# A change to a kernel

A Trainium2 kernel in Tile. Each change is traced through the code before it is run; then its result is given, and at the end why.

## The inputs

From the reference program:

~~~python
kernel_name = 'mk_gnn_resnorm_d1_gnn_r8_6c7342'
_drawn_inputs = setup_inputs
def setup_inputs(seed: int=0):
    np.random.seed(seed)
    _w = jnp.asarray
    def _rec_inputs():
        import jax
        import jax.numpy as jnp
        _gk = jax.random.key(seed)
        x = -0.0005121 + 1.001 * jax.random.normal(jax.random.fold_in(_gk, 1), (12500, 64), jnp.float32)
        _s = jax.random.randint(jax.random.fold_in(_gk, 2), (100000,), 0, 12500, jnp.int32)
        _d = jax.random.randint(jax.random.fold_in(_gk, 3), (100000,), 0, 12500, jnp.int32)
        _loop = jnp.arange(12500, dtype=jnp.int32)
        src = jnp.concatenate([_s, _d, _loop])
        dst = jnp.concatenate([_d, _s, _loop])
        _o = jnp.argsort(dst, stable=True)
        src = src[_o]
        dst = dst[_o]
        edge_attr_32 = 0.000216709 + 1.00012 * jax.random.normal(jax.random.fold_in(_gk, 12), (212500, 32), jnp.float32)
        return (x, src, dst, edge_attr_32)
    x, src, dst, edge_attr_32 = _rec_inputs()
    def _L0_gnn_setup():
        import jax, jax.numpy as jnp
        import numpy as np
        N_NODES = 6250
        N_EDGES = 100000
        D_NODE = 64
        D_EDGE = 32
        D_HID = 128
        def _mlp(x, W1, b1, W2, b2):
            return jax.nn.relu(x @ W1 + b1) @ W2 + b2
        key = jax.random.key(seed)
        ks = jax.random.split(key, 12)
        inp = {'nodes': jax.random.normal(ks[0], (N_NODES, D_NODE), dtype=jnp.float32), 'row': jax.random.randint(ks[1], (N_EDGES,), 0, N_NODES, dtype=jnp.int32), 'col': jax.random.randint(ks[2], (N_EDGES,), 0, N_NODES, dtype=jnp.int32), 'edge_features': jax.random.normal(ks[3], (N_EDGES, D_EDGE), dtype=jnp.float32)}
        d_in_msg = 2 * D_NODE + D_EDGE
        inp['mW1'] = jax.random.normal(ks[4], (d_in_msg, D_HID), dtype=jnp.float32) / np.sqrt(d_in_msg)
        inp['mb1'] = jnp.zeros((D_HID,), dtype=jnp.float32)
        inp['mW2'] = jax.random.normal(ks[5], (D_HID, D_NODE), dtype=jnp.float32) / np.sqrt(D_HID)
        inp['mb2'] = jnp.zeros((D_NODE,), dtype=jnp.float32)
        d_in_upd = 2 * D_NODE
        inp['uW1'] = jax.random.normal(ks[6], (d_in_upd, D_HID), dtype=jnp.float32) / np.sqrt(d_in_upd)
        inp['ub1'] = jnp.zeros((D_HID,), dtype=jnp.float32)
        inp['uW2'] = jax.random.normal(ks[7], (D_HID, D_NODE), dtype=jnp.float32) / np.sqrt(D_HID)
        inp['ub2'] = jnp.zeros((D_NODE,), dtype=jnp.float32)
        return inp
    _L0_gnn_all = _L0_gnn_setup()
    _L0_gnn_in = {k: v for k, v in _L0_gnn_all.items() if k in ('mW1', 'mb1', 'mW2', 'mb2', 'uW1', 'ub1', 'uW2', 'ub2')}
    del _L0_gnn_all
    return {'x': x, 'src': src, 'dst': dst, 'edge_attr_32': edge_attr_32, 'L0_gnn_mW1': _L0_gnn_in['mW1'], 'L0_gnn_mb1': _L0_gnn_in['mb1'], 'L0_gnn_mW2': _L0_gnn_in['mW2'], 'L0_gnn_mb2': _L0_gnn_in['mb2'], 'L0_gnn_uW1': _L0_gnn_in['uW1'], 'L0_gnn_ub1': _L0_gnn_in['ub1'], 'L0_gnn_uW2': _L0_gnn_in['uW2'], 'L0_gnn_ub2': _L0_gnn_in['ub2']}
def setup_inputs(seed=0):
    import zlib
    import numpy as np
    out = dict(_drawn_inputs(seed))
    spreads = {'L0_gnn_mb1': (0.0, 0.1),
     'L0_gnn_mb2': (0.0, 0.1),
     'L0_gnn_ub1': (0.0, 0.437),
     'L0_gnn_ub2': (0.0, 0.358)}
    factors = {}
    for name, (base, spread) in spreads.items():
        noise = np.random.default_rng([zlib.crc32(name.encode()), seed]).standard_normal(out[name].shape)
        drawn = base * np.exp(spread * noise) if base else spread * noise
        out[name] = jnp.asarray(drawn.astype(out[name].dtype))
    for name, factor in factors.items():
        out[name] = (out[name] * factor).astype(out[name].dtype)
    return out
~~~

## The kernel

This version passes the check below.

~~~python
from contextlib import ExitStack
import numpy as np
import concourse.bass as bass
import concourse.tile as tile
from concourse import mybir
from concourse.masks import make_identity
from concourse._compat import with_exitstack
F32 = mybir.dt.float32
BF16 = mybir.dt.bfloat16
I32 = mybir.dt.int32
U8 = mybir.dt.uint8
AF = mybir.ActivationFunctionType
ALU = mybir.AluOpType
ET = mybir.EngineType
PSUM = bass.MemoryType.PSUM
DRAM = bass.MemoryType.DRAM
P = 128
N = 12500
E = 212500
D = 64
DE = 32
H = 128
EPS = 1e-5
W = 32
TG = 3
GE = TG * P
G = (E + GE - 1) // GE
SB = 4
AHEAD = 16
RING = AHEAD + 4
BLOCKS = 3
NW = 2 * SB
COUNT = 96
NH = 3
NT = (E + P - 1) // P
NP = N + 44
CH = 512
NEAR_NODES = 1024
BITS = 16
LIMITS = (0, 12, 18)
SHORT = 10
LEAD = 6
TIMES = 4
BEGIN = 18
CHECKED = 8
VCOLS = (12, 8)
ACOLS = (12, 12)
COLS = sum(VCOLS + ACOLS)
SPAN = 8
def tiles_of(g):
    n = min(GE, E - g * GE)
    return [min(P, n - j * P) for j in range((n + P - 1) // P)]
def plan():
    import math
    def least(g):
        q = min(1.0, g * GE / E)
        return g * GE * N / E - 6.0 * math.sqrt((E - N) * q * (1 - q)) * N / E - 6
    chunks, b = [], 0
    for e in [c * CH for c in range(1, N // CH + 1)] + [N]:
        n = e - b
        chunks.append((b, *((P, n // P) if n % P == 0 else (n // 2, 2)),
                       next((g for g in range(G) if least(g) >= e), G)))
        b = e
    return chunks
PLAN = plan()
TABLE = [(b, min(4, (NP - b) // P)) for b in range(0, NP, CH)]
FIRST_FREE = 6 + len(TABLE) - 1
COPIED = []
while BEGIN - (-P * (len(COPIED) + 1) // COLS) < G - SHORT:
    COPIED.append(BEGIN - (-P * (len(COPIED) + 1) // COLS))
class Own:
    def __init__(self, nc, ctx):
        def on(name, *shape, of=nc.sbuf_tensor):
            return ctx.enter_context(of(name, list(shape), F32)).ap()
        self.s = [on(f"own_s{i}", P, TG, D + W) for i in range(RING)]
        self.st = [on(f"own_st{i}", P, SB * GE) for i in range(BLOCKS)]
        self.wm = [on(f"own_wm{i}", P, H) for i in range(NW)]
        self.h = [on(f"own_h{i}", P, TG, H) for i in range(NH)]
        self.ident = on("own_ident", P, P)
        self.one = on("own_one", P, 1)
        self.at = (nc.sbuf_base + 31) // 32 * 32
        self.xc = on("own_xc", P, NP)
        self.agg = on("own_agg", P, NP)
        self.ps = [[on(f"own_ps{i}{k}", P, 512, of=nc.psum_tensor) for k in range(3)]
                   for i in range(2)]
@with_exitstack
def ordered(ctx: ExitStack, tc: tile.TileContext, a, own, ok):
    nc = tc.nc
    x, out = a["x"], a["out"]
    const = ctx.enter_context(tc.tile_pool(name="const", bufs=1))
    dram = ctx.enter_context(tc.tile_pool(name="dram", bufs=1, space=DRAM))
    rowp = ctx.enter_context(tc.tile_pool(name="rows", bufs=2))
    iop = ctx.enter_context(tc.tile_pool(name="iota_ps", bufs=1, space=PSUM))
    ups = ctx.enter_context(tc.tile_pool(name="upd_ps", bufs=1, space=PSUM))
    ixp = ctx.enter_context(tc.tile_pool(name="index", bufs=2))
    early = ctx.enter_context(ExitStack())
    temp = early.enter_context(tc.tile_pool(name="temp", bufs=1))
    ident, wm = own.ident, own.wm
    xc, agg = own.xc, own.agg
    xc_bytes = xc.bitcast(U8)
    src_sb = const.tile([P, NT], I32, name="src_sb")
    first = 16 * TG
    nc.sync.dma_start(src_sb[:, :first], a["src"][:, :first])
    loads, places_by, copy_by, relu_by, sums_by, wm_by, turn_by = ({} for _ in range(7))
    efs_by, hidden_by = {}, {}
    columned = set(COPIED)
    def after(first, *others):
        tc.declare_no_dep(first.ins, group="quiet", reason="waits for the last of a step")
        for i in others:
            tc.add_manual_dep(
                first.ins, i.ins.name,
                mybir.DependencyInfo(mybir.DependencyClass.Sync, mybir.DependencyReason.DATA),
                reason="the kernel's own rings",
            )
        return first
    before = {}
    def ordered_by_steps(i):
        engine = i.ins.engine
        tc.declare_no_dep(i.ins, group="features", keep=before.get(engine, []),
                          reason="TensorE's step has read what the last turn of the ring wrote")
        tc.add_to_no_dep_group("features", i.ins)
        before[engine] = [i.ins]
        return i
    def gather(g):
        s = own.s[g % RING]
        loads[g] = [
            nc.gpsimd.indirect_dma_start(
                out=s[:p, j, :D], out_offset=None, in_=x[:, :],
                in_offset=bass.IndirectOffsetOnAxis(
                    ap=src_sb[:p, g * TG + j : g * TG + j + 1], axis=0),
            )
            for j, p in enumerate(tiles_of(g)) if j or g not in columned
        ]
        for i in loads[g]:
            after(i, *([turn_by[g - RING]] if g >= RING else []))
    iota_i = const.tile([P, W], F32, name="iota_i")
    nc.gpsimd.iota(iota_i, pattern=[[1, W]], base=0, channel_multiplier=0,
                   allow_small_or_imprecise_dtypes=True)
    ident_t = const.tile([P, P], F32, name="ident_t")
    make_identity(nc, ident_t)
    for g in range(AHEAD):
        gather(g)
    ones = const.tile([P, P], F32, name="ones")
    nc.vector.memset(ones, 1.0)
    eps = const.tile([P, 1], F32, name="eps")
    nc.vector.memset(eps, EPS)
    zero = const.tile([P, NP // P], F32, name="zero")
    nc.vector.memset(zero, 0.0)
    nc.vector.tensor_copy(ident, ident_t)
    nc.vector.memset(own.one, 1.0)
    iota = iop.tile([P, W], F32, name="iota")
    nc.vector.tensor_copy(iota, iota_i)
    nc.vector.memset(xc[:, N:], 0.0)
    first_i = temp.tile([P, G], I32, name="first_i")
    nc.sync.dma_start(first_i, a["firsts"].to_broadcast([P, G]))
    dlc_i = temp.tile([P, G * TG], I32, name="dlc_i")
    nc.sync.dma_start(dlc_i, a["dst_cols"])
    def rest(n0, n1):
        nc.scalar.activation(xc[D : D + W, n0:n1],
                             ident[D : D + W, D : D + 1].to_broadcast([W, n1 - n0]), AF.Copy)
    nc.sync.dma_start(xc[COUNT : COUNT + 1, :].rearrange("o (p n) -> o p n", p=P), zero)
    w1b = const.tile([D + 1, H], F32, name="w1b")
    nc.scalar.dma_start(w1b[:D, :], a["mW1"][D : 2 * D, :])
    nc.scalar.dma_start(w1b[D :, :], a["mb1"][None, :])
    nc.scalar.dma_start(xc[:D, :NEAR_NODES], a["xT"][:, :NEAR_NODES])
    rest(0, NEAR_NODES)
    wm_loads = [
        [nc.sync.dma_start(t[:D, :], a["mW1"][:D, :]),
         nc.sync.dma_start(t[D + W :, :], a["mW1"][2 * D :, :])] for t in wm
    ]
    def bit(k):
        nodes = [NEAR_NODES + (N - NEAR_NODES) * i // BITS for i in (k, k + 1)]
        tiles = [first + (NT - first) * i // BITS for i in (k, k + 1)]
        nc.sync.dma_start(src_sb[:, slice(*tiles)], a["src"][:, slice(*tiles)])
        nc.sync.dma_start(xc[:D, slice(*nodes)], a["xT"][:, slice(*nodes)])
    halves = [(0, G // 2), (G // 2, G)]
    firsts_f = [own.ps[0][k][:, : g1 - g0] for k, (g0, g1) in enumerate(halves)]
    for f, (g0, g1) in zip(firsts_f, halves):
        nc.vector.tensor_copy(f, first_i[:, g0:g1])
    high = temp.tile([1, G], F32, name="high")
    nc.vector.memset(high, float(N - 1))
    for g0, g1 in zip(LIMITS, [*LIMITS[1:], FIRST_FREE]):
        nc.vector.memset(high[:, g0:g1], float(CH * (1 + max(1, g0 - 6)) - W))
    start_f = temp.tile([1, G], F32, name="start_f")
    for f, (g0, g1) in zip(firsts_f, halves):
        nc.vector.tensor_scalar(start_f[:, g0:g1], f[0:1, :], 0.0, None, ALU.max)
    nc.vector.tensor_tensor(start_f, start_f, high, ALU.min)
    start_i = const.tile([1, G], I32, name="start_i")
    nc.vector.tensor_copy(start_i, start_f)
    dlc = const.tile([P, G * TG], F32, name="dlc")
    nc.vector.tensor_copy(dlc, dlc_i)
    for f, (g0, g1) in zip(firsts_f, halves):
        part = dlc[:, g0 * TG : g1 * TG].rearrange("p (g j) -> p g j", j=TG)
        nc.vector.tensor_tensor(
            part, part, f.unsqueeze(2).to_broadcast([P, g1 - g0, TG]), ALU.subtract)
    w2t = const.tile([D, H], F32, name="w2t")
    nc.scalar.dma_start(w2t, a["mW2T"])
    b2 = const.tile([D, 1], F32, name="b2")
    nc.scalar.dma_start(b2, a["mb2"][:, None])
    u1s = const.tile([D, H], F32, name="u1s")
    nc.scalar.dma_start(u1s, a["uW1"][D:, :])
    ux = const.tile([COUNT + 1, H], F32, name="ux")
    nc.vector.memset(ux, 0.0)
    nc.scalar.dma_start(ux[:D, :], a["uW1"][:D, :])
    nc.scalar.dma_start(ux[D : D + 1, :], a["ub1"][None, :])
    u2 = const.tile([H, D], F32, name="u2")
    nc.scalar.dma_start(u2, a["uW2"])
    same = const.tile([D + 1, D], F32, name="same")
    nc.vector.tensor_copy(same[:D], ident_t[:D, :D])
    nc.scalar.dma_start(same[D :, :], a["ub2"][None, :])
    nc.scalar.activation(agg.rearrange("p (a b) -> p a b", a=P),
                         zero.unsqueeze(1).to_broadcast([P, P, NP // P]), AF.Copy)
    rest(NEAR_NODES, NP)
    wc = const.tile([H, H], F32, name="wc")
    starts, rows_at, indices, columns_by = {}, {}, {}, {}
    by_dst = dram.tile([NP, H], F32, name="by_dst")
    written = []
    up = None
    def combined():
        wps = ups.tile([H, CH], F32, name="u_ps").rearrange("p (n h) -> p n h", n=4)
        nc.tensor.matmul(wps[:, 0], w2t, u1s, start=True, stop=True)
        nc.tensor.matmul(wps[0:1, 1], b2, u1s, start=True, stop=True)
        nc.vector.tensor_copy(wc, wps[:, 0])
        nc.vector.tensor_copy(ux[COUNT : COUNT + 1, :], wps[0:1, 1])
    def ordered_edges():
        off = temp.tile([P, G * TG], F32, name="off")
        valid = temp.tile([P, 2], F32, name="valid")
        nc.vector.tensor_scalar(off, dlc, 0.0, 0.0, ALU.is_ge, ALU.add, accum_out=valid[:, 0:1])
        nc.vector.tensor_scalar(off, dlc, W - 1.0, 0.0, ALU.is_le, ALU.add, accum_out=valid[:, 1:2])
        low = temp.tile([1, G], F32, name="low")
        opens = [0, *(closes for *_, closes in PLAN)]
        for (base, *_), g0, g1 in zip([*PLAN, (N,)], opens, [*opens[1:], G]):
            if g0 < g1:
                nc.vector.memset(low[:, g0:g1], float(base))
        wrong = temp.tile([1, 2, G], F32, name="wrong")
        nwrong = temp.tile([1, 1], F32, name="nwrong")
        first_f = temp.tile([1, G], F32, name="first_f")
        nc.vector.tensor_copy(first_f, first_i[0:1, :])
        nc.vector.tensor_tensor(wrong[:, 0], first_f, low, ALU.is_lt)
        nc.vector.tensor_tensor(wrong[:, 1], first_f, high, ALU.is_gt)
        nc.vector.tensor_reduce(nwrong, wrong, mybir.AxisListType.XY, ALU.add)
        vps = ups.tile([H, CH], F32, name="u_ps")
        for i in range(2):
            nc.tensor.matmul(vps[0:1, 0:1], ones[:, 0:1], valid[:, i : i + 1], start=i == 0,
                             stop=i == 1)
        nv = temp.tile([1, 1], F32, name="nv")
        nc.vector.tensor_tensor(nv, vps[0:1, 0:1], nwrong, ALU.subtract)
        nc.vector.tensor_scalar(ok, nv, float(E + P * G * TG), None, ALU.is_equal)
    def inputs(b):
        if b * SB >= G:
            return
        c0, c1 = b * SB * GE, min(E, (b + 1) * SB * GE)
        efs_by[b] = nc.sync.dma_start(own.st[b % BLOCKS][D + W :, : c1 - c0], a["efT"][:, c0:c1])
        after(efs_by[b], *([hidden_by[(b - BLOCKS + 1) * SB - 1]] if b >= BLOCKS else []))
    def columns(g):
        t, c = own.st[g // SB % BLOCKS], (g % SB) * GE
        return t, c, sum(tiles_of(g))
    def places(b):
        g, n = b * SB, min(SB, G - b * SB)
        if n <= 0:
            return
        _, v = nc.values_load_multi_w_load_instructions(
            start_i[0:1, g : g + n], engines=[ET.DVE], min_val=0, max_val=N - 1,
            skip_runtime_bounds_check_because="they were clamped to the nodes on the chip",
        )
        for i in range(n):
            starts[g + i] = v[i]
    def projected(c):
        base, n = TABLE[c]
        ps = ups.tile([H, CH], F32, name="u_ps").rearrange("p (n h) -> p n h", n=4)
        for j in range(n):
            nc.tensor.matmul(ps[:, j], xc[: D + 1, base + j * P :][:, :P], w1b,
                             start=True, stop=True)
        t = rowp.tile([P, 4, H], F32, name="t")
        nc.scalar.activation(t[:, :n], ps[:, :n], AF.Copy)
        written.append(after(nc.sync.dma_start(
            by_dst[base : base + n * P, :].rearrange("(n p) h -> p n h", n=n), t[:, :n])))
    def window(g):
        if g >= G:
            return
        if g % SB == 0:
            n = min(SB, G - g)
            _, v = nc.values_load_multi_w_load_instructions(
                start_i[0:1, g : g + n], engines=[ET.SP], min_val=0, max_val=N - 1,
                skip_runtime_bounds_check_because="they were clamped to the nodes on the chip",
            )
            rows_at.update(zip(range(g, g + n), v))
        wm_by[g] = nc.sync.dma_start(wm[g % NW][D : D + W, :],
                                     by_dst[bass.ds(rows_at.pop(g), W), :])
        after(wm_by[g], *written, *([hidden_by[g - NW]] if g >= NW else []))
        written.clear()
    def onehot(g):
        if g >= G:
            return
        places_by[g] = nc.vector.tensor_tensor(
            own.s[g % RING][:, :, D:], iota.unsqueeze(1).to_broadcast([P, TG, W]),
            dlc[:, g * TG : (g + 1) * TG].unsqueeze(2).to_broadcast([P, TG, W]), ALU.is_equal,
        )
        after(places_by[g], *([sums_by[g - RING]] if g >= RING else []))
    def turn(g, ps):
        s = own.s[g % RING]
        xt = ps[0][: D + W, :GE]
        did = [
            nc.tensor.transpose(xt[:, j * P : j * P + p], s[:p, j, :], ident[:p, :p])
            for j, p in enumerate(tiles_of(g))
        ]
        def copy(step):
            t, c, n = columns(g)
            turn_by[g] = step
            whole = [(slice(D + W), slice(n))]
            apart = [(slice(D, D + W), slice(P)), (slice(D + W), slice(P, n))]
            copies = [
                ordered_by_steps(
                    after(nc.scalar.activation(t[r, c : c + n][:, m], xt[r, m], AF.Copy), step))
                for r, m in (apart if g in columned else whole)
            ]
            if g >= BLOCKS * SB:
                after(copies[0], hidden_by[g - BLOCKS * SB])
            copy_by[g] = copies
            return copies
        return did, [*loads.pop(g), places_by[g]], copy
    def hidden(g, ps):
        t, c, n = columns(g)
        sizes = tiles_of(g)
        pre = ps[1][:, : TG * H].rearrange("p (j h) -> p j h", h=H)
        did = [
            nc.tensor.matmul(pre[:p, j, :], t[:, c + j * P : c + j * P + p], wm[g % NW],
                             start=True, stop=True)
            for j, p in enumerate(sizes)
        ]
        needs = [*copy_by[g], *columns_by.get(g, {}).values(), wm_by[g], efs_by[g // SB],
                 *(wm_loads[g] if g < NW else ())]
        def relu(step):
            hidden_by[g] = step
            h = own.h[g % NH]
            if len(set(sizes)) == 1:
                relu_by[g] = [nc.vector.tensor_scalar(h, pre, 0.0, None, ALU.max)]
            else:
                relu_by[g] = [nc.vector.tensor_scalar(h[:p, j, :], pre[:p, j, :], 0.0, None, ALU.max)
                              for j, p in enumerate(sizes)]
            for i in relu_by[g]:
                after(i, step, *([sums_by[g - NH]] if g >= NH else []))
            return relu_by[g]
        return did, needs, relu
    def sums(g, ps):
        h, s = own.h[g % NH], own.s[g % RING]
        sizes = tiles_of(g)
        sg = ps[2][:, : TIMES * W].rearrange("p (t w) -> p t w", w=W)
        counted = ps[2][0:1, TIMES * W :][:, :W]
        did = []
        for j, p in enumerate(sizes):
            did.append(nc.tensor.matmul(
                sg, h[:p, j, :],
                s[:p, j, D:].unsqueeze(1).to_broadcast([p, TIMES, W]),
                start=j == 0, stop=j == len(sizes) - 1))
        for j, p in enumerate(sizes):
            did.append(nc.tensor.matmul(counted, own.one[:p], s[:p, j, D:],
                                        start=j == 0, stop=j == len(sizes) - 1))
        def add(step):
            sums_by[g] = step
            at = bass.ds(starts.pop(g), W)
            count = xc[COUNT : COUNT + 1, at]
            if between:
                between.pop()()
            a = after(nc.vector.tensor_tensor(agg[:, at], sg[:, 0, :], agg[:, at], ALU.add), step)
            return [a, after(nc.vector.tensor_tensor(count, counted, count, ALU.add), step)]
        return did, [*relu_by[g], *copy_by[g]], add
    def update(base, p, n):
        rows, q = slice(base, base + p * n), p * n
        def inner():
            u_ps = ups.tile([H, CH], F32, name="u_ps")
            nc.tensor.matmul(u_ps[:, :q], wc, agg[:, rows], start=True, stop=False)
            nc.tensor.matmul(u_ps[:, :q], ux, xc[: COUNT + 1, rows], start=False, stop=True)
            return u_ps
        def relu(u_ps):
            u = up.tile([H, CH], F32, name="u")
            nc.scalar.activation(u[:, :q], u_ps[:, :q], AF.Relu)
            return u
        def outer(u):
            y = ups.tile([H, CH], F32, name="u_ps")[:, : 4 * D].rearrange("p (n d) -> p n d", n=4)
            for k in range(n):
                at = k * p
                nc.tensor.matmul(y[:p, k], xc[: D + 1, base + at : base + at + p], same,
                                 start=True, stop=False)
                nc.tensor.matmul(y[:p, k], u[:, at : at + p], u2, start=False, stop=True)
            return y
        def stats(y):
            parts = up.tile([P, 4, nc.vector.BN_STATS_DIM], F32, name="stats")
            mv = up.tile([P, 4, nc.vector.BN_AGGR_DIM], F32, name="mv")
            for k in range(n):
                nc.vector.bn_stats(parts[:p, k], y[:p, k])
                nc.vector.bn_aggr(mv[:p, k], parts[:p, k])
            return y, mv
        def root(ym):
            y, mv = ym
            rstd = up.tile([P, 4], F32, name="rstd")
            nc.scalar.activation(rstd[:p, :n], mv[:p, :n, 1], AF.Sqrt, bias=eps[:p])
            return y, mv, rstd
        def scaled(ymr):
            y, mv, rstd = ymr
            nc.vector.reciprocal(rstd[:p, :n], rstd[:p, :n])
            o = up.tile([P, 4, D], F32, name="o")
            for k in range(n):
                nc.vector.tensor_scalar(
                    o[:p, k], y[:p, k], mv[:p, k, 0:1], rstd[:p, k : k + 1],
                    ALU.subtract, ALU.mult,
                )
            queue = nc.scalar if base + q == N else nc.sync
            queue.dma_start(out[rows, :].rearrange("(n p) d -> p n d", p=p), o[:p, :n])
        return [inner, relu, outer, stats, root, scaled]
    def indexes(i):
        n = min(SPAN * COLS, P * len(COPIED) - i * SPAN * COLS)
        if n > 0:
            indices[i] = ixp.tile([1, SPAN * COLS], I32, name="index")
            nc.sync.dma_start(indices[i][:, :n], a["src_copied"][:, i * SPAN * COLS :][:, :n])
    def addresses(i):
        if i in indices:
            t = indices[i][:, : min(SPAN * COLS, P * len(COPIED) - i * SPAN * COLS)]
            nc.vector.tensor_scalar(t, t, 4.0, float(own.at), ALU.mult, ALU.add)
    def registers(k, *parts):
        i, n = divmod(k - BEGIN, SPAN)
        if i < 0:
            return
        all_parts = [*((ET.DVE, c) for c in VCOLS), *((ET.Activation, c) for c in ACOLS)]
        for part in parts:
            engine, count = all_parts[part]
            c0 = (k - BEGIN) * COLS + sum(c for _, c in all_parts[:part])
            count = min(count, P * len(COPIED) - c0)
            if count <= 0:
                return
            b = c0 - i * SPAN * COLS
            _, v = nc.values_load_multi_w_load_instructions(
                indices[i][0:1, b : b + count], engines=[engine],
                min_val=own.at, max_val=own.at + 4 * (N - 1),
                skip_runtime_bounds_check_because="a source is one of the nodes",
            )
            held[part] = engine, c0, v
    def fetch(*parts):
        for part in parts:
            engine, c0, v = held.pop(part, (None, 0, ()))
            for q, at in enumerate(v, c0):
                g, c = COPIED[q // P], q % P
                t, first_c, _ = columns(g)
                o = t.bitcast(U8)[:D, 4 * (first_c + c) : 4 * (first_c + c + 1)]
                x_at = xc_bytes[:D, bass.ds(at - own.at, 4)]
                by = columns_by.setdefault(g, {})
                new = engine not in by
                if engine == ET.DVE:
                    by[engine] = nc.vector.tensor_copy(o, x_at)
                else:
                    by[engine] = nc.scalar.activation(o, x_at, AF.Copy)
                ordered_by_steps(after(by[engine],
                                       *([hidden_by[g - BLOCKS * SB]] if new else [])))
    waiting = [(closes, update(base, p, n)) for base, p, n, closes in PLAN]
    now = []
    def step_update(g):
        nonlocal now
        if not now and waiting and waiting[0][0] <= g:
            steps = waiting.pop(0)[1]
            now = [steps[0](), *steps[1:]]
        elif now:
            got = now[1](now[0])
            now = [got, *now[2:]] if len(now) > 2 else []
    users = {part: [[], []] for part in (turn, hidden, sums)}
    def step(*work):
        parts, used = [], []
        for part, g in work:
            ps, old = own.ps[g % 2], users[part][g % 2]
            parts.append((part, g, *part(g, ps)))
            used += old
        did = [i for p in parts for i in p[2]]
        after(did[0], *used, *(i for p in parts for i in p[3]))
        for i in did[:-1]:
            tc.no_tile_sem_insts.add(i.ins.name)
            tc.add_to_no_dep_group("quiet", i.ins)
        for g in [g for part, g, *_ in parts if part is sums]:
            step_update(g)
        for part, g, _, _, follow in parts:
            users[part][g % 2] = follow(did[-1])
    inputs(0)
    inputs(1)
    for g in range(LEAD):
        onehot(g)
    places(0)
    projected(0)
    projected(1)
    for g in range(SB):
        window(g)
    indexes(0)
    made = summed = 0
    between, held = [], {}
    for k in range(G):
        if k < BITS:
            bit(k)
        if 1 < k < len(TABLE):
            projected(k)
        if k == CHECKED:
            addresses(0)
            combined()
            ordered_edges()
            early.close()
            up = ctx.enter_context(tc.tile_pool(name="upd", bufs=2))
        if k % SB == 2:
            inputs(k // SB + 2)
        if k % SB == 1:
            places(k // SB + 1)
        if k < G - SHORT:
            between.append(lambda: registers(k, 0))
            step((turn, k), *([(hidden, k - 2)] if k > 1 else []),
                 *([(sums, k - 4)] if k > 3 else []))
            made, summed = max(0, k - 1), max(0, k - 3)
            if between:
                between.pop()()
            fetch(0)
        else:
            step((turn, k))
            for _ in range(2):
                if summed < made:
                    step((sums, summed))
                    summed += 1
            for _ in range(2):
                if made <= k:
                    step((hidden, made))
                    made += 1
        window(k + SB)
        onehot(k + LEAD)
        if k < G - SHORT:
            for part in range(1, len(VCOLS + ACOLS)):
                registers(k, part)
                fetch(part)
            if k >= BEGIN and (k - BEGIN) % SPAN == 0:
                indexes((k - BEGIN) // SPAN + 1)
            if k >= BEGIN and (k - BEGIN) % SPAN == SPAN - 2:
                addresses((k - BEGIN) // SPAN + 1)
        if k + AHEAD < G:
            gather(k + AHEAD)
    while summed < G:
        step((sums, summed))
        summed += 1
    while now or waiting:
        step_update(G)
R = 4
FULL = E // (P * R)
TAIL = E - FULL * R * P
LOAD = 4
NEAR = 3
ROWS = (N + P + P - 1) // P * P
SUMS = H + 1
CHUNKS = [(c * P * R, P, R) for c in range(N // (P * R))]
REST = N - len(CHUNKS) * P * R
CHUNKS.append((N - REST, REST // 2, 2))
assert REST % 2 == 0 and REST // 2 <= P and 0 < TAIL < P
@with_exitstack
def unordered(ctx: ExitStack, tc: tile.TileContext, a, own):
    nc = tc.nc
    x, out, src, dst = a["x"], a["out"], a["src"], a["dst_cols"]
    mW1, mb1, uW1 = a["mW1"], a["mb1"], a["uW1"]
    const = ctx.enter_context(tc.tile_pool(name="zconst", bufs=1))
    dram = ctx.enter_context(tc.tile_pool(name="zdram", bufs=1, space=DRAM))
    NF = FULL * R
    src_sb, dst_sb = (own.agg[:, i * (NF + 1) : (i + 1) * (NF + 1)].bitcast(I32) for i in (0, 1))
    nc.sync.dma_start(src_sb, src)
    nc.scalar.dma_start(dst_sb, dst[:, : NF + 1])
    w1ab = const.tile([D + 1, 2, H], F32, name="w1ab")
    nc.sync.dma_start(w1ab[:D], mW1[0 : 2 * D, :].rearrange("(s k) h -> k s h", s=2))
    nc.vector.memset(w1ab[D : D + 1, 0, :], 0.0)
    nc.sync.dma_start(w1ab[D : D + 1, 1, :], mb1[None, :])
    w1c = const.tile([DE, H], F32, name="w1c")
    nc.sync.dma_start(w1c, mW1[2 * D :, :])
    w2 = const.tile([H, D], F32, name="w2")
    nc.sync.dma_start(w2, a["mW2"])
    b2 = const.tile([1, D], F32, name="zb2")
    nc.sync.dma_start(b2, a["mb2"][None, :])
    u1 = const.tile([D, 2, H], F32, name="u1")
    nc.sync.dma_start(u1, uW1.rearrange("(s k) h -> k s h", s=2))
    u1b = const.tile([H, 1], F32, name="u1b")
    nc.sync.dma_start(u1b, a["ub1"][:, None])
    u2 = const.tile([H, D], F32, name="zu2")
    nc.sync.dma_start(u2, a["uW2"])
    u2b = const.tile([1, D], F32, name="zu2b")
    nc.sync.dma_start(u2b, a["ub2"][None, :])
    xT_sb = own.xc[: D + 1, :N]
    nc.vector.memset(xT_sb[D : D + 1, :], 1.0)
    nc.scalar.dma_start(xT_sb[:D, :], a["xT"])
    ident = const.tile([P, P], F32, name="zident")
    make_identity(nc, ident)
    ones = const.tile([P, P], F32, name="zones")
    nc.vector.memset(ones, 1.0)
    eps = const.tile([P, 1], F32, name="zeps")
    nc.vector.memset(eps, EPS)
    before = const.tile([P, P], F32, name="before")
    nc.gpsimd.affine_select(
        before, ones, pattern=[[-1, P]], base=0, channel_multiplier=1,
        compare_op=ALU.is_gt, fill=0.0,
    )
    spare = const.tile([P, 1], F32, name="spare")
    nc.gpsimd.iota(spare, pattern=[[0, 1]], base=N, channel_multiplier=1,
                   allow_small_or_imprecise_dtypes=True)
    dst_f, away = (own.agg[:, i * (NF + 1) : (i + 1) * (NF + 1)] for i in (2, 3))
    nc.vector.tensor_copy(dst_f, dst_sb)
    nc.vector.tensor_scalar(away, dst_f, -1.0, spare, ALU.mult, ALU.add)
    tables = [dram.tile([ROWS, SUMS], F32, name=f"sums{r}") for r in range(R)]
    per = ROWS // P
    part = per // 3
    assert part * 3 == per
    with tc.tile_pool(name="zero", bufs=1) as zp:
        zero = zp.tile([P, part * SUMS], F32, name="zzero")
        nc.vector.memset(zero, 0.0)
        for t in tables:
            flat = t.rearrange("(p a) w -> p (a w)", p=P)
            for k in range(3):
                nc.sync.dma_start(flat[:, k * part * SUMS : (k + 1) * part * SUMS], zero)
    by_src = dram.tile([N, H], F32, name="by_src")
    by_dst = dram.tile([N, H], F32, name="zby_dst")
    with tc.tile_pool(name="nodes", bufs=3) as np_, tc.tile_pool(
        name="znodes_ps", bufs=1, space=PSUM
    ) as nps:
        for base, p, n in CHUNKS:
            s = np_.tile([P, R, H], F32, name="za")
            d = np_.tile([P, R, H], F32, name="zb")
            ps = nps.tile([P, R, 2, H], F32, name="zps")
            for k in range(n):
                nc.tensor.matmul(
                    ps[:p, k].rearrange("p s h -> p (s h)"), xT_sb[:, base + k : base + p * n : n],
                    w1ab.rearrange("k s h -> k (s h)"), start=True, stop=True,
                )
            nc.vector.tensor_copy(s[:p, :n], ps[:p, :n, 0, :])
            nc.scalar.activation(d[:p, :n], ps[:p, :n, 1, :], AF.Copy)
            rows = slice(base, base + p * n)
            nc.sync.dma_start(by_src[rows, :].rearrange("(p n) h -> p n h", p=p), s[:p, :n])
            nc.scalar.dma_start(by_dst[rows, :].rearrange("(p n) h -> p n h", p=p), d[:p, :n])
    with tc.tile_pool(name="zef", bufs=3) as efp, tc.tile_pool(
        name="zedge", bufs=3
    ) as ep, tc.tile_pool(name="zedge_ps", bufs=2, space=PSUM) as eps_:
        ef_tiles = {}
        gathered = {}
        span = LOAD * R * P
        def load(b):
            c0, c1 = b * span, min(E, (b + 1) * span)
            if c0 < c1:
                t = efp.tile([DE, span], F32, name="ef_t")
                nc.sync.dma_start(t[:, : c1 - c0], a["efT"][:, c0:c1])
                ef_tiles[b] = t
        def tiles(g):
            return (R, P) if g < FULL else (1, TAIL)
        def gather(g):
            m, p = tiles(g)
            at = 4 * (NF + 1) + g % (NEAR + 2) * 2 * R * H
            s, d = (own.agg[:, at + i * R * H :][:, : R * H].rearrange("p (r h) -> p r h", h=H)
                    for i in (0, 1))
            for j in range(m):
                t = g * R + j
                for o, table, idx in ((s, by_src, src_sb), (d, by_dst, dst_sb)):
                    nc.gpsimd.indirect_dma_start(
                        out=o[:p, j, :], out_offset=None, in_=table[:, :],
                        in_offset=bass.IndirectOffsetOnAxis(ap=idx[:p, t : t + 1], axis=0),
                    )
            gathered[g] = s, d
        def edges(g):
            m, p = tiles(g)
            t0 = g * R
            row = eps_.tile([P, R, P], F32, name="row", tag="zps")
            same = ep.tile([P, R, P], F32, name="same")
            sums = ep.tile([P, R, SUMS], F32, name="sums")
            earlier = ep.tile([P, R], F32, name="earlier")
            unused = ep.tile([P, P], F32, name="unused")
            rows_to = ep.tile([P, R], I32, name="rows_to")
            go = ep.tile([P, R], F32, name="go")
            for j in range(m):
                nc.tensor.transpose(
                    row[:p, j, :p], dst_f[:p, t0 + j : t0 + j + 1].to_broadcast([p, p]),
                    ident[:p, :p],
                )
            for j in range(m):
                col = dst_f[:p, t0 + j : t0 + j + 1]
                nc.vector.scalar_tensor_tensor(
                    same[:p, j, :p], row[:p, j, :p], col, ones[:p, :p],
                    op0=ALU.is_equal, op1=ALU.mult, accum_out=sums[:p, j, H:SUMS],
                )
                nc.vector.scalar_tensor_tensor(
                    unused[:p, :p], row[:p, j, :p], col, before[:p, :p],
                    op0=ALU.is_equal, op1=ALU.mult, accum_out=earlier[:p, j : j + 1],
                )
            nc.vector.scalar_tensor_tensor(
                go[:p, :m], earlier[:p, :m], 0.0, away[:p, t0 : t0 + m],
                op0=ALU.is_gt, op1=ALU.mult,
            )
            nc.vector.tensor_tensor(rows_to[:p, :m], go[:p, :m], dst_f[:p, t0 : t0 + m], ALU.add)
            hp = eps_.tile([P, R, H], F32, name="hp", tag="zps")
            t = ef_tiles[g // LOAD]
            for j in range(m):
                c = (g % LOAD) * R * P + j * P
                nc.tensor.matmul(hp[:p, j, :], t[:, c : c + p], w1c, start=True, stop=True)
            s, d = gathered.pop(g)
            pre = ep.tile([P, R, H], F32, name="zpre")
            nc.vector.tensor_tensor(pre[:p, :m], hp[:p, :m], s[:p, :m], ALU.add)
            nc.vector.tensor_tensor(pre[:p, :m], pre[:p, :m], d[:p, :m], ALU.add)
            h = ep.tile([P, R, H], F32, name="zh")
            nc.scalar.activation(h[:p, :m], pre[:p, :m], AF.Relu)
            sp = eps_.tile([P, R, H], F32, name="sp", tag="zps")
            for j in range(m):
                nc.tensor.matmul(sp[:p, j, :], same[:p, j, :p], h[:p, j, :], start=True, stop=True)
            nc.scalar.activation(sums[:p, :m, :H], sp[:p, :m], AF.Copy)
            for j in range(m):
                nc.gpsimd.indirect_dma_start(
                    out=tables[j][:, :],
                    out_offset=bass.IndirectOffsetOnAxis(ap=rows_to[:p, j : j + 1], axis=0),
                    in_=sums[:p, j, :], in_offset=None, compute_op=ALU.add,
                )
        load(0)
        load(1)
        for g in range(NEAR):
            gather(g)
        for g in range(FULL + 1):
            if g % LOAD == 0:
                load(g // LOAD + 2)
            if g + NEAR <= FULL:
                gather(g + NEAR)
            edges(g)
    with tc.tile_pool(name="zupd", bufs=2) as up, tc.tile_pool(
        name="zupd_in", bufs=2
    ) as ip, tc.tile_pool(name="zupd_ps", bufs=2, space=PSUM) as ups:
        for base, p, n in CHUNKS:
            rows = slice(base, base + p * n)
            q = p * n
            tab = ip.tile([P, R, R, SUMS], F32, name="tab")
            for r in range(R):
                eng = nc.sync if r % 2 else nc.scalar
                eng.dma_start(
                    tab[:p, r, :n], tables[r][rows, :].rearrange("(p n) w -> p n w", p=p)
                )
            xin = ip.tile([P, R, D], F32, name="zxin")
            nc.sync.dma_start(xin[:p, :n], x[rows, :].rearrange("(p n) d -> p n d", p=p))
            nc.vector.tensor_tensor(tab[:p, 0, :n], tab[:p, 0, :n], tab[:p, 1, :n], ALU.add)
            nc.vector.tensor_tensor(tab[:p, 2, :n], tab[:p, 2, :n], tab[:p, 3, :n], ALU.add)
            nc.vector.tensor_tensor(tab[:p, 0, :n], tab[:p, 0, :n], tab[:p, 2, :n], ALU.add)
            hT_ps = ups.tile([H, P * R], F32, name="hT_ps", tag="zps")
            cT_ps = ups.tile([1, P * R], F32, name="cT_ps", tag="zps")
            for k in range(n):
                nc.tensor.transpose(hT_ps[:, k * p : (k + 1) * p], tab[:p, 0, k, :H], ident[:p, :p])
                nc.tensor.transpose(cT_ps[:, k * p : (k + 1) * p], tab[:p, 0, k, H:SUMS],
                                    ident[:p, :p])
            hT = up.tile([H, P * R], F32, name="hT")
            nc.scalar.activation(hT[:, :q], hT_ps[:, :q], AF.Copy)
            cT = up.tile([1, P * R], F32, name="cT")
            nc.vector.tensor_copy(cT[:, :q], cT_ps[:, :q])
            ag_ps = ups.tile([D, P * R], F32, name="ag_ps", tag="zps")
            nc.tensor.matmul(ag_ps[:, :q], w2, hT[:, :q], start=True, stop=False)
            nc.tensor.matmul(ag_ps[:, :q], b2, cT[:, :q], start=False, stop=True)
            ag = up.tile([D, P * R], F32, name="ag")
            nc.vector.tensor_copy(ag[:, :q], ag_ps[:, :q])
            xk = up.tile([D, P * R], F32, name="xk")
            for k in range(n):
                nc.vector.tensor_copy(xk[:, k * p : (k + 1) * p],
                                      xT_sb[:D, base + k : base + q : n])
            u_ps = ups.tile([H, P * R], F32, name="zu_ps", tag="zps")
            nc.tensor.matmul(u_ps[:, :q], u1[:, 0, :], xk[:, :q], start=True, stop=False)
            nc.tensor.matmul(u_ps[:, :q], u1[:, 1, :], ag[:, :q], start=False, stop=True)
            u = up.tile([H, P * R], F32, name="zu")
            nc.scalar.activation(u[:, :q], u_ps[:, :q], AF.Relu, bias=u1b)
            o_ps = ups.tile([P, R, D], F32, name="o_ps", tag="zps")
            for k in range(n):
                nc.tensor.matmul(o_ps[:p, k], u[:, k * p : (k + 1) * p], u2,
                                 start=True, stop=False)
                nc.tensor.matmul(o_ps[:p, k], ones[:1, :p], u2b, start=False, stop=True)
            y = up.tile([P, R, D], F32, name="zy")
            nc.vector.tensor_tensor(y[:p, :n], o_ps[:p, :n], xin[:p, :n], ALU.add)
            stats = up.tile([P, R, nc.vector.BN_STATS_DIM], F32, name="zstats")
            mv = up.tile([P, R, nc.vector.BN_AGGR_DIM], F32, name="zmv")
            for k in range(n):
                nc.vector.bn_stats(stats[:p, k], y[:p, k])
                nc.vector.bn_aggr(mv[:p, k], stats[:p, k])
            rstd = up.tile([P, R], F32, name="zrstd")
            nc.scalar.activation(rstd[:p, :n], mv[:p, :n, 1], AF.Sqrt, bias=eps[:p])
            nc.vector.reciprocal(rstd[:p, :n], rstd[:p, :n])
            o = up.tile([P, R, D], F32, name="zo")
            for k in range(n):
                nc.vector.tensor_scalar(
                    o[:p, k], y[:p, k], mv[:p, k, 0:1], rstd[:p, k : k + 1],
                    ALU.subtract, ALU.mult,
                )
            nc.sync.dma_start(out[rows, :].rearrange("(p n) d -> p n d", p=p), o[:p, :n])
@with_exitstack
def gnn_layer(ctx: ExitStack, nc, a):
    own = Own(nc, ctx)
    tc = ctx.enter_context(tile.TileContext(nc))
    flag = ctx.enter_context(tc.tile_pool(name="flag", bufs=1))
    ok = flag.tile([1, 1], I32, name="ok")
    with tc.manual_schedule():
        ordered(tc, a, own, ok)
    good = nc.values_load(ok[0:1, 0:1], min_val=0, max_val=1,
                          skip_runtime_bounds_check_because="a comparison's result")
    with tc.If(good == 0):
        with tc.manual_schedule():
            unordered(tc, a, own)
def kernel(**inputs):
    import concourse.bacc as bacc
    from concourse.bass_utils import run_bass_kernel_spmd
    v = {k.removeprefix("L0_gnn_"): np.asarray(a) for k, a in inputs.items()}
    x, ef = v["x"], v["edge_attr_32"]
    def padded(d, n, fill):
        return np.concatenate([d, np.full(n - len(d), fill, d.dtype)])
    arrays = {
        "x": x,
        "xT": x.T,
        "src": padded(v["src"], NT * P, 0).reshape(NT, P).T,
        "src_copied": np.concatenate([v["src"][g * GE :][:P] for g in COPIED])[None],
        "dst_cols": padded(v["dst"], G * TG * P, -1).reshape(G * TG, P).T,
        "firsts": v["dst"][::GE].reshape(1, G),
        "efT": ef.T,
        "mW2T": v["mW2"].T,
    }
    for k in ("mW1", "mb1", "mW2", "mb2", "uW1", "ub1", "uW2", "ub2"):
        arrays[k] = v[k]
    nc = bacc.Bacc("TRN2", target_bir_lowering=False, num_devices=1)
    given, args = {}, {}
    for k, a in arrays.items():
        given[f"in_{k}"] = a = np.ascontiguousarray(a)
        args[k] = nc.dram_tensor(f"in_{k}", a.shape, mybir.dt.from_np(a.dtype),
                                 kind="ExternalInput").ap()
    args["out"] = nc.dram_tensor("out", (N, D), F32, kind="ExternalOutput").ap()
    gnn_layer(nc, args)
    r = run_bass_kernel_spmd(nc, [given], core_ids=[0])
    return r.results[0]["out"]
~~~

## The check

Each version is built for the chip and then run in the instruction-level simulator with its race detector on. The run must end, and the outputs must be finite and agree with the reference within bounds. A version can fail by a data race, a semaphore race, a deadlock, NaN or inf, wrong values, a read of memory that it has not written, or a refusal by the build. The simulator fills memory that was never written with NaN and refuses most reads of bytes that still belong to an earlier tile. Tile gives a tile its slot at its first write; tiles of one tag take their slots in the order in which the code first writes them, while other ready work may be reordered; a deadlock over slots is found when the kernel is built.

## Change 1, to the kernel above

~~~diff
--- before.py
+++ after.py
@@ -43,8 +43,8 @@
 TIMES = 4
 BEGIN = 18
 CHECKED = 8
-VCOLS = (12, 8)
-ACOLS = (12, 12)
+VCOLS = (12, 12)
+ACOLS = (12, 8, 8)
 COLS = sum(VCOLS + ACOLS)
 SPAN = 8
 def tiles_of(g):
@@ -80,6 +80,7 @@
         self.one = on("own_one", P, 1)
         self.at = (nc.sbuf_base + 31) // 32 * 32
         self.xc = on("own_xc", P, NP)
+        self.agg_at = (nc.sbuf_base + 31) // 32 * 32
         self.agg = on("own_agg", P, NP)
         self.ps = [[on(f"own_ps{i}{k}", P, 512, of=nc.psum_tensor) for k in range(3)]
                    for i in range(2)]
@@ -187,6 +188,15 @@
     nc.vector.tensor_tensor(start_f, start_f, high, ALU.min)
     start_i = const.tile([1, G], I32, name="start_i")
     nc.vector.tensor_copy(start_i, start_f)
+    sums_at = const.tile([1, G // SB + 1, 2, SB], I32, name="sums_at")
+    nc.vector.memset(sums_at[:, G // SB].bitcast(F32), 0.0)
+    for i, base in enumerate((own.agg_at, own.at)):
+        for g0, g1 in ((0, G // SB * SB), (G // SB * SB, G)):
+            b0, n = g0 // SB, min(SB, g1 - g0)
+            nc.vector.tensor_scalar(
+                sums_at[:, b0 : b0 + (g1 - g0) // n, i, :n],
+                start_f[:, g0:g1].rearrange("o (b n) -> o b n", n=n), 4.0, float(base),
+                ALU.mult, ALU.add)
     dlc = const.tile([P, G * TG], F32, name="dlc")
     nc.vector.tensor_copy(dlc, dlc_i)
     for f, (g0, g1) in zip(firsts_f, halves):
@@ -260,11 +270,15 @@
         if n <= 0:
             return
         _, v = nc.values_load_multi_w_load_instructions(
-            start_i[0:1, g : g + n], engines=[ET.DVE], min_val=0, max_val=N - 1,
+            sums_at[0:1, b], engines=[ET.DVE], min_val=own.at, max_val=own.agg_at + 4 * (N - 1),
             skip_runtime_bounds_check_because="they were clamped to the nodes on the chip",
         )
+        reason = "they are the starts, which were clamped to the nodes on the chip"
         for i in range(n):
-            starts[g + i] = v[i]
+            starts[g + i] = [
+                nc.s_assert_within(v[j * SB + i], base, base + 4 * (N - 1),
+                                   skip_runtime_bounds_check_because=reason)
+                for j, base in enumerate((own.agg_at, own.at))]
     def projected(c):
         base, n = TABLE[c]
         ps = ups.tile([H, CH], F32, name="u_ps").rearrange("p (n h) -> p n h", n=4)
@@ -358,11 +372,12 @@
                                         start=j == 0, stop=j == len(sizes) - 1))
         def add(step):
             sums_by[g] = step
-            at = bass.ds(starts.pop(g), W)
-            count = xc[COUNT : COUNT + 1, at]
+            to, count_to = starts.pop(g)
+            to = agg.bitcast(U8)[:, bass.ds(to - own.agg_at, 4 * W)].bitcast(F32)
+            count = xc_bytes[COUNT : COUNT + 1, bass.ds(count_to - own.at, 4 * W)].bitcast(F32)
             if between:
                 between.pop()()
-            a = after(nc.vector.tensor_tensor(agg[:, at], sg[:, 0, :], agg[:, at], ALU.add), step)
+            a = after(nc.vector.tensor_tensor(to, sg[:, 0, :], to, ALU.add), step)
             return [a, after(nc.vector.tensor_tensor(count, counted, count, ALU.add), step)]
         return did, [*relu_by[g], *copy_by[g]], add
     def update(base, p, n):
~~~

### Trace

1. Hunks in order.
- `VCOLS`/`ACOLS`: `COLS` goes from 44 to 52, with 5 parts instead of 4. This touches `COPIED`, the `index` tile (`SPAN * COLS`), `registers`, `fetch`, `src_copied`.
- `self.agg_at`: a new constant, taken before `own_agg` is allocated.
- `sums_at`: a new `const` I32 tile, one memset and four VectorE `tensor_scalar`s reading `start_f`.
- `places`: loads 8 DVE values from `sums_at[0:1, b]`; `starts[g]` becomes a pair.
- `add`: `agg` and the count row are addressed by byte offset through U8 views.

2. Constants. GE = 384, G = ceil(212500/384) = 554 (553·384 = 212352, a tail of 148 edges). `G - SHORT` = 544. `G // SB` = 138, so `sums_at` is [1, 139, 2, 4], 4448 bytes per partition. The `index` tile grows from 352 to 416 words, times 2 bufs, 512 bytes more. The SBUF total cannot be formed, since pool padding and reuse after `early.close()` are not printed; growth is about 5 KiB.

3. `agg_at`. Does it equal the address of `own_agg`? It is `sbuf_base` rounded up to 32, read just before `on("own_agg", ...)`. `own_xc` starts at `own.at` and holds NP·4 = 50176 bytes = 1568·32, so `agg_at` = `at` + 50176 with no rounding gap. In any case `add` subtracts `own.agg_at` again, so the offset within `agg` is 4·start whatever the constant is.

4. Writes of `sums_at`. For (0, 552): b0 = 0, n = 4, output `[:, 0:138, i, :4]`, input 552 values as [1, 138, 4]. For (552, 554): b0 = 138, n = 2, output `[:, 138:139, i, :2]`, input [1, 1, 2]. Entries `[138, i, 2:4]` are left out by these and covered by `memset(sums_at[:, G // SB].bitcast(F32), 0.0)`, so every word is written. `start_f` is complete after the `ALU.min` line and `temp` is open until k = 8. Values stay under 224 KiB, far below 2^24, so the fp32 arithmetic is exact and the I32 result is a whole number. All operands are SBUF on partition 0. The neighbours on VectorE are `tensor_copy(start_i, start_f)` (a read of `start_f`) and `tensor_copy(dlc, dlc_i)` (unrelated); these are pool tiles with no `declare_no_dep`, so the dependencies are tracked.

5. `places`. Layout `[b, i, n]` flattens to index i·4 + n, and `v[j * SB + i]` has j = 0 for `agg_at`, j = 1 for `at`, the order used in the writes. `to, count_to = starts.pop(g)` unpacks in that order too. `places(0)` serves g = 0..3; k = 1 gives b = 1; k = 549 gives b = 138, n = 2, which uses v[0], v[1], v[4], v[5]; k = 553 gives b = 139, n = -2, and returns before indexing. Do the zero fillers at b = 138 break `min_val=own.at`? They are below it, but the load carries `skip_runtime_bounds_check_because` and v[2], v[3], v[6], v[7] are never used.

6. `add`. Offset range is 0..4·12499 = 49996; plus 128 bytes gives 50124 ≤ 50176, inside both tensors. The offset is a multiple of 4 at run time. The SBUF page of the Trainium skill says a register-held start is not checked for alignment by the compiler back end and warns that a misaligned one is untried; this one is aligned. After `.bitcast(F32)` the shapes are [128, 32] and [1, 32], matching `sg[:, 0, :]` and `counted`. Each instruction has one PSUM and one SBUF input. The bytes are the same as the old `agg[:, at]`; both `after(..., step)` calls remain. The lines of `bitcast` on a dynamically sliced view are not printed.

7. `COPIED`. Entry m is 18 + ceil(128(m+1)/52), below 544: ceil ≤ 525 gives m+1 ≤ 213 (128·213/52 = 524.3 → 543). So 213 groups: 21, 23, 26, ..., 543, 27264 columns. Gaps are 2 or 3, hence distinct groups.

8. Are the columns written before `hidden(g)` reads them? Column q is fetched at k = 18 + floor(q/52). Group m's last column 128m+127 falls at k ≤ g − 1: for m = 0, k = 20, g = 21; for m = 212, q = 27263 → k = 542, g = 543, and 542 < 544. `hidden(g)` is traced at k = g + 2 (for g = 543, at k = 544 in the tail) and needs `columns_by.get(g, {}).values()`, the last copy per engine.

9. Do they overwrite a block too early? The first column 128m falls at k = 18 + floor(128m/52). g − k = ceil(2.46(m+1)) − floor(2.46m) ≤ 4. The copy waits on `hidden_by[g - 12]`, with g − 12 ≤ k − 8, traced at k − 6 or earlier, so the key exists: m = 0 needs `hidden_by[9]` at k = 18. Same columns, since `g // SB % BLOCKS` and `g % SB` repeat every 12. The first copy per engine has that wait and `ordered_by_steps` keeps the chain on the engine. No cycle arises: the awaited step is older than the copy.

10. Parts. `all_parts` = DVE 12, DVE 12, ACT 12, ACT 8, ACT 8, with offsets 0, 12, 24, 36, 44, ending at 52. `range(1, 5)` runs `registers`/`fetch` for parts 1..4; part 0 goes through `between`. At k = 542, c0 = 27248: part 0 takes 12, part 1 takes min(12, 4) = 4, later parts return and `fetch` pops the empty default. At k = 543 all counts are ≤ 0.

11. `index` ring. Span i covers k = 18+8i..25+8i, b + count ≤ 416. Last i = 65: n = 27264 − 27040 = 224; k = 542 reads b = 208..223, inside. `indexes(65)` is traced at k = 530, `addresses(65)` at k = 536, before k = 538. `indexes(66)` at k = 538 has n < 0, and is skipped. With bufs = 2, tile i+1 is first written at k = 18+8i, after tile i−1's last reader at k = 17+8i. The host array `src_copied` has 213·128 entries, each group being full.

12. DVE registers. At k ≡ 1 (mod 4) `places` loads groups k+3..k+6 while sums up to k−5 are done. Live groups k−4..k+6 number 11: 11 values before, 22 now. Part 0 adds 12 during `add` in the same step: 34 against 23 before. After that step 20 + 12 = 32. Since base equals the tensor's address, `to - own.agg_at` plus the base can fold away, though the lowering is not printed. ScalarE's largest part remains 12. The Trainium skill does not say how many registers an engine has, so this is an open risk for the build, not a finding.

13. Weighing. No unwritten read, index error, or lost wait follows from the printed lines. The riskiest new access is the byte-addressed `to` in `add`; `ALU.min` with `high` ≤ N − 1 keeps it in bounds, the factor 4.0 keeps it aligned, and `after(..., step)` orders it behind the matmuls. The residual risks are all build refusals: registers (34 live), SBUF growth of about 5 KiB, and the bitcast of a dynamic slice. None is shown by a printed line. The forecast is a pass, with a refusal as the likeliest alternative.

Verdict before the run: it passes the check (chance of passing: 66 in 100).

### Result

The version passed the check.

## Why change 1 passed

A near version read memory that it had not written, or went out of bounds:

~~~text
RuntimeError: Attempt to read data for sbuf tensor sums_at_284 (id: 57) accessed memory that's partially uninitialized
~~~

From that version to this one:

~~~diff
--- before.py
+++ after.py
@@ -190,4 +190,5 @@
     nc.vector.tensor_copy(start_i, start_f)
     sums_at = const.tile([1, G // SB + 1, 2, SB], I32, name="sums_at")
+    nc.vector.memset(sums_at[:, G // SB].bitcast(F32), 0.0)
     for i, base in enumerate((own.agg_at, own.at)):
         for g0, g1 in ((0, G // SB * SB), (G // SB * SB, G)):
~~~

The weakest place is the last block of `sums_at`. With G = 554 and SB = 4 the tile has `G // SB + 1` = 139 blocks of 2 × 4 words. The loop `((0, G // SB * SB), (G // SB * SB, G))` fills blocks 0 to 137 whole. For groups 552 and 553 it has n = 2 and writes only `[138, i, :2]`. `places(138)`, traced at k = 549, loads the whole of `sums_at[0:1, b]`, 8 words, of which the loop wrote 4.

The line `nc.vector.memset(sums_at[:, G // SB].bitcast(F32), 0.0)` writes the other four, `[138, i, 2:4]`, before the load. They become v[2], v[3], v[6] and v[7], which `for i in range(n)` never uses.

The near version lacks only that line, and its message names `sums_at_284` as "partially uninitialized". The message does not name the reading instruction, but the load in `places` is the only reader of `sums_at` in the code. The rule comes from the check and the message: in a load like this one, a read of unwritten bytes is refused even when the values are then dropped. The kernel before the change needed no fill, since it loaded `start_i[0:1, g : g + n]`, only the n written words.

The pass is a simulator result; the byte-offset accesses in `add` on the chip are not run.

The trace in hindsight. Step 4 decided it: it saw that `[138, i, 2:4]` is left out by the loop and covered by the memset, and step 5 followed the fillers through `places(138)`. Step 13 ranked the byte-addressed `to` in `add` as riskiest, while the near version shows the fault at the `sums_at` load. Steps 2, 6 and 12 rested on unprinted lines: the SBUF total, `bitcast` of a dynamic slice, the register lowering and limit. The result settles these doubts for the build: it accepts the space, the views and the register count, which step 12 estimated at 34.

To carry over. When a change regroups a per-group table into fixed-size blocks and loads a whole block at a time, check the last, partly filled block: every word the load covers needs a writer, even the words whose values are dropped afterwards.
